# Building the three-part value tables of the first chunk: work moved from GpSimd alone to ScalarE and GpSimd together, with the comparison heads rebalanced

A Trainium2 kernel in raw Bass, reviewed for correctness before it was run.

## The reference

~~~python
import numpy as np
import jax
import jax.numpy as jnp
def _softmax(x, axis=-1):
    return jax.nn.softmax(x, axis=axis)
def _gelu(x):
    return jax.nn.gelu(x, approximate=True)
def _silu(x):
    return jax.nn.silu(x)
def _sigmoid(x):
    return jax.nn.sigmoid(x)
def _layernorm(x, axis=-1, eps=1e-05):
    m = jnp.mean(x, axis=axis, keepdims=True)
    v = jnp.var(x, axis=axis, keepdims=True)
    return (x - m) / jnp.sqrt(v + eps)
def _scatter_add(tgt, idx, src, axis=0):
    return tgt.at[idx].add(src)
def _segment_sum(src, seg, n):
    return jax.ops.segment_sum(src, seg, n)
kernel_name = 'mk_adj_resnorm_d1_adj_r2_649efa'
def setup_inputs(seed: int=0):
    np.random.seed(seed)
    _w = jnp.asarray
    def _rec_inputs():
        import jax
        import jax.numpy as jnp
        _gk = jax.random.key(seed)
        x = -0.000929 + 1 * jax.random.normal(jax.random.fold_in(_gk, 1), (8192, 128), jnp.float32)
        _w = (1.0 + jnp.arange(8192, dtype=jnp.float32)) ** (-0.5)
        _w = _w / _w.mean()
        _pij = jnp.clip(0.00195312 * _w[:, None] * _w[None, :], 0.0, 1.0)
        _a = jax.random.uniform(jax.random.fold_in(_gk, 2), (8192, 8192)) < _pij
        _af = _a.astype(jnp.float32)
        adj = _af
        return (x, adj)
    x, adj = _rec_inputs()
    def _L0_gnn_setup():
        import jax, jax.numpy as jnp
        import numpy as np
        N, IN_DIM, OUT_DIM, HEADS = (2048, 128, 128, 4)
        D_K = OUT_DIM // HEADS
        NEG_SLOPE = 0.2
        key = jax.random.key(seed)
        k1, k2, k3, k4, k5 = jax.random.split(key, 5)
        H = jax.random.normal(k1, (N, IN_DIM), dtype=jnp.float32)
        A = jax.random.randint(k2, (N, N), 0, 2).astype(jnp.float32)
        W = jax.random.normal(k3, (OUT_DIM, IN_DIM), dtype=jnp.float32) * (1.0 / np.sqrt(IN_DIM))
        a_l = jax.random.normal(k4, (HEADS, D_K), dtype=jnp.float32) * 0.1
        a_r = jax.random.normal(k5, (HEADS, D_K), dtype=jnp.float32) * 0.1
        return {'H': H, 'A': A, 'W': W, 'a_l': a_l, 'a_r': a_r}
    _L0_gnn_all = _L0_gnn_setup()
    _L0_gnn_in = {k: v for k, v in _L0_gnn_all.items() if k in ('W', 'a_l', 'a_r')}
    del _L0_gnn_all
    return {'x': x, 'adj': adj, 'L0_gnn_W': _L0_gnn_in['W'], 'L0_gnn_a_l': _L0_gnn_in['a_l'], 'L0_gnn_a_r': _L0_gnn_in['a_r']}
def reference(x, adj, L0_gnn_W, L0_gnn_a_l, L0_gnn_a_r):
    import jax
    import jax.numpy as jnp
    def _L0_gnn_ref(H, A, W, a_l, a_r):
        import jax, jax.numpy as jnp
        import numpy as np
        N, IN_DIM, OUT_DIM, HEADS = (2048, 128, 128, 4)
        D_K = OUT_DIM // HEADS
        NEG_SLOPE = 0.2
        n = H.shape[0]
        A_tilde = A + jnp.eye(n, dtype=A.dtype)
        mask = A_tilde > 0
        Wh = (H @ W.T).reshape(n, HEADS, D_K)
        score_l = jnp.einsum('nhd,hd->nh', Wh, a_l)
        score_r = jnp.einsum('nhd,hd->nh', Wh, a_r)
        e = score_l[:, :, None] + score_r.T[None, :, :]
        e = jnp.where(e >= 0, e, NEG_SLOPE * e)
        e = jnp.where(mask[:, None, :], e, -jnp.inf)
        alpha = jax.nn.softmax(e, axis=2)
        out = jnp.einsum('nhm,mhd->nhd', alpha, Wh).reshape(n, OUT_DIM)
        return jax.nn.elu(out)
    x = _layernorm(x + _L0_gnn_ref(x, adj, L0_gnn_W, L0_gnn_a_l, L0_gnn_a_r), axis=-1)
    return x
_drawn_inputs = setup_inputs
def setup_inputs(seed=0):
    import zlib
    import numpy as np
    out = dict(_drawn_inputs(seed))
    spreads = {}
    factors = {}
    for name, (base, spread) in spreads.items():
        noise = np.random.default_rng([zlib.crc32(name.encode()), seed]).standard_normal(out[name].shape)
        drawn = base * np.exp(spread * noise) if base else spread * noise
        out[name] = jnp.asarray(drawn.astype(out[name].dtype))
    for name, factor in factors.items():
        out[name] = (out[name] * factor).astype(out[name].dtype)
    return out
~~~

## The kernel before

This version passed the check below.

~~~python
import numpy as np
import concourse.bass as bass
from concourse import mybir
from contextlib import ExitStack
def gat_kernel(nc, x, adj, W, a_l, a_r, out):
    fp32, bf16, fp8, i32 = mybir.dt.float32, mybir.dt.bfloat16, mybir.dt.float8e4, mybir.dt.int32
    ALU, ACT, AX = mybir.AluOpType, mybir.ActivationFunctionType, mybir.AxisListType
    P = 128
    N, D = x.shape
    H, DK = a_l.shape
    SLOPE, EPS = 0.2, 1e-5
    NT = N // P
    J = 4
    CN = J * P
    NCH = N // CN
    PAIRS = 4
    TURNS = NCH // 2
    CP = PAIRS * TURNS
    E = DK + 1
    S3 = 3 * E
    ITEMS = H * J * 2
    PB = 512 // S3
    BANKS = -(-ITEMS // PB)
    DW = D + 2 * H
    BIG = 2.0 ** 100
    ONE8 = 0x38383838
    SHARED = 5216
    VSLOTS = PAIRS
    def on_scalar(t, k, i):
        if isinstance(t, int) and t == 0:
            return H // 2 + (1 if (k, i) in FIRST_EXTRA else 0)
        return H // 2 + (1 if (k, i) in EXTRA else 0)
    FIRST_EXTRA = ((0, 0), (1, 0), (2, 0), (3, 0))
    EXTRA = ((1, 0),)
    ctx = ExitStack()
    with ctx:
        def sb(name, shape, dt):
            return ctx.enter_context(nc.sbuf_tensor(name, shape, dt))
        def sem(name):
            return ctx.enter_context(nc.semaphore(name))
        l_dram = nc.dram_tensor("l_scratch", [NCH, H * J, P], fp32, kind="Internal").ap()
        vtab = sb("vtab", [P, NT, 2 * H * S3], bf16)
        abuf = sb("abuf", [P, 2, J, CN], fp32)
        lrow = sb("lrow", [P, 2, H, CN], fp32)
        MB = H * 2 * CN // 4
        MC = (H - 1) * 2 * CN // 4
        VB = 2 * 2 * H * S3 // 2
        work = sb("work", [P, 4 * MB + 2 * MC + 4 * VB], fp32)
        wh = vtab[:, :, 0:2 * DW].bitcast(fp32)
        bmask = work[:, 0:4 * MB].bitcast(fp8).rearrange("p (s h n) -> p s h n", s=4, h=H)
        cmask = work[:, 4 * MB:4 * MB + 2 * MC].bitcast(fp8).rearrange("p (s h n) -> p s h n", s=2, h=H - 1)
        vring = work[:, 4 * MB + 2 * MC:4 * MB + 2 * MC + 4 * VB].bitcast(bf16).rearrange("p (s i e) -> p s i e", s=4, i=2)
        amask = sb("amask", [P, 4, 2 * CN], fp8)
        identf = sb("identf", [P, P], fp32)
        identb = sb("identb", [P, P], bf16)
        w_nat = sb("w_nat", [P, P], fp32)
        w_t = sb("w_t", [P, DW], fp32)
        acol = sb("acol", [P, 2], fp32)
        ablk = sb("ablk", [P, 2 * H], fp32)
        shared = sb("shared", [P, SHARED], fp32)
        used = {"early": 0, "late": 0}
        def carve(when, shape):
            size = int(np.prod(shape))
            at = used[when]
            used[when] += size
            assert used[when] <= SHARED
            names = [f"d{i}" for i in range(len(shape))]
            return shared[:, at:at + size].rearrange(f"p ({' '.join(names)}) -> p {' '.join(names)}",
                                                     **dict(zip(names, shape)))
        def early(*shape):
            return carve("early", shape)
        def late(*shape):
            return carve("late", shape)
        xs = early(4, J, P)
        x_t = early(2, CN)
        used["early"] = (VSLOTS + 2) * 2 * H * 2 * E
        vv = early(NT, H, 2)
        rmax1 = sb("rmax1", [P, H], fp32)
        rmax = sb("rmax", [P, H], fp32)
        rtab = sb("rtab", [P, NT, 2 * H], fp32)
        rring = sb("rring", [P, PAIRS, 2, 2 * H], fp32)
        dr = early(NT, H)
        tl = early(NT, H)
        um = early(2, NT, H)
        lcols = early(NT * H)
        l_t = early(2, P)
        uu = sb("uu", [P, NCH, ITEMS], fp32)
        used["early"] = 0
        vf = early(VSLOTS, 2 * H * 2, E)
        vr = early(2, 2 * H * 2, E)
        acc = late(ITEMS, E)
        dn = sb("dn", [P, ITEMS], fp32)
        den = sb("den", [P, ITEMS // 2], fp32)
        rden = sb("rden", [P, ITEMS // 2], fp32)
        wgt = sb("wgt", [P, ITEMS], fp32)
        pm = late(ITEMS, DK)
        ov = late(J, P)
        mn = late(J, P)
        em = late(J, P)
        zz = late(J, P)
        assert used["late"] >= (VSLOTS + 2) * 2 * H * 2 * E + NT * H * 2
        xr = late(J, P)
        st = sb("st", [P, J, 6], fp32)
        mv = sb("mv", [P, J, 2], fp32)
        epsc = sb("epsc", [P, 2 * J], fp32)
        vrs = sb("vrs", [P, J], fp32)
        yout = late(J, P)
        psum = ctx.enter_context(nc.psum_tensor("psum", [P, BANKS, 512], fp32))
        trp = ctx.enter_context(nc.psum_tensor("trp", [P, 2, CN], bf16))
        consts_zero, consts, w_in, a_in = sem("consts_zero"), sem("consts"), sem("w_in"), sem("a_in")
        w_tr, w_copied, ablk_done, wa_done, wt_done = (sem(s) for s in ("w_tr", "w_copied", "ablk_done", "wa_done", "wt_done"))
        x_in = [sem(f"x_in{s}") for s in range(4)]
        x_tr, x_copied, wh_done, wh_copied = sem("x_tr"), sem("x_copied"), sem("wh_done"), sem("wh_copied")
        rmax1_done, rmax_done, tab_step, tab_done = sem("rmax1_done"), sem("rmax_done"), sem("tab_step"), sem("tab_done")
        exp_done, l_tr, l_copied, l_stored = sem("exp_done"), sem("l_tr"), sem("l_copied"), sem("l_stored")
        v_prod, v_hi, v_rest, v_mid, v_lo = (sem(s) for s in ("v_prod", "v_hi", "v_rest", "v_mid", "v_lo"))
        part_step, v_late = sem("part_step"), sem("v_late")
        a_loaded = [sem("a_loaded0"), sem("a_loaded1")]
        diag_done, tr_done, evac_done = sem("diag_done"), sem("tr_done"), sem("evac_done")
        v_in = [sem(f"v_in{k}") for k in range(PAIRS)]
        r_ready = sem("r_ready")
        lrow_in, cmp_act, cmp_dve = sem("lrow_in"), sem("cmp_act"), sem("cmp_dve")
        b_ready, c_ready, mm_done, bank_free = sem("b_ready"), sem("c_ready"), sem("mm_done"), sem("bank_free")
        amask_used = sem("amask_used")
        acc_read, dn_step, w_ready = bank_free, sem("dn_step"), sem("w_ready")
        pool_step, mn_ready, em_ready, zz_ready, z_step = (sem(s) for s in ("pool_step", "mn_ready", "em_ready", "zz_ready", "z_step"))
        mv_ready, y_ready, y_stored, xr_in = sem("mv_ready"), sem("y_ready"), sem("y_stored"), sem("xr_in")
        passed = {str(e): sem(f"passed{i}") for i, e in enumerate(
            (nc.sync.engine, nc.tensor.engine, nc.scalar.engine, nc.vector.engine, nc.gpsimd.engine))}
        POOL_STEPS = 5
        block = ctx.enter_context(nc.Block())
        def wait(eng, s, value):
            if not (isinstance(value, int) and value <= 0):
                eng.wait_ge(s, value)
        def repeat(eng, count, body):
            body(0)
            with eng.Fori(1, count) as i:
                body(i)
        def is_zero(c):
            return isinstance(c, int) and c == 0
        def settle(eng):
            eng.sem_inc(passed[str(eng.engine)], 1)
        def group_of(c, t, s):
            return (c + 2 * t + s) & (NCH - 1)
        @block.sync
        def _(sp):
            sp.dma_start(w_nat[:, :], W[:, :]).then_inc(w_in, 16)
            sp.dma_start(acol[:, 0:1], a_l.rearrange("h (k o) -> (h k) o", o=1)).then_inc(a_in, 16)
            sp.dma_start(acol[:, 1:2], a_r.rearrange("h (k o) -> (h k) o", o=1)).then_inc(a_in, 16)
            def x_groups(i):
                for s in range(4):
                    g = 4 * i + s
                    wait(sp, x_tr, g - 3)
                    settle(sp)
                    src = x[bass.ds(g * CN, CN), :].rearrange("(j p) d -> p j d", p=P)
                    sp.dma_start(xs[:, s], src).then_inc(x_in[s], 16)
            def a_group(c, t, s):
                q = NCH * c + 2 * t + s
                wait(sp, tr_done, 2 * (q - 1))
                settle(sp)
                col = group_of(c, t, s) * CN
                src = adj[bass.ds(c * CN, CN), bass.ds(col, CN)].rearrange("(j p) m -> p j m", p=P)
                sp.dma_start(abuf[:, s], src).then_inc(a_loaded[s], 16)
            def load_lrow(c):
                src = l_dram[bass.ds(c, 1)].rearrange("o i p -> o (i p)").to_broadcast([P, H * CN])
                dst = lrow[:, bass.ds(c & 1, 1)].rearrange("q o h n -> q (o h n)")
                sp.dma_start(dst, src).then_inc(lrow_in, 16)
            def loads(c, t):
                for s in range(2):
                    a_group(c, t, s)
            def rest_of_chunk(c, first):
                with sp.Fori(1, 3) as t:
                    loads(c, t)
                wait(sp, cmp_act, CP * c)
                wait(sp, cmp_dve, CP * c)
                if not first:
                    settle(sp)
                load_lrow((c + 1) & (NCH - 1))
                wait(sp, zz_ready, c)
                if first:
                    sp.wait_ge(exp_done, 4)
                settle(sp)
                sp.dma_start(xr[:, :], x[bass.ds(c * CN, CN), :].rearrange("(j p) d -> p j d", p=P)).then_inc(xr_in, 16)
                if not first:
                    sp.wait_ge(y_ready, c)
                    settle(sp)
                    store_y(c - 1)
                with sp.Fori(3, TURNS) as t:
                    loads(c, t)
            def store_y(c):
                sp.dma_start(out[bass.ds(c * CN, CN), :].rearrange("(j p) d -> p j d", p=P), yout[:, :]).then_inc(y_stored, 16)
            repeat(sp, NCH // 4, x_groups)
            a_group(0, 0, 0)
            a_group(0, 0, 1)
            sp.wait_ge(l_copied, 1)
            sp.dma_start(l_dram.rearrange("(a c) i p -> (c i) a p", a=2), l_t[:, :]).then_inc(l_stored, 16)
            sp.wait_ge(l_stored, 16)
            load_lrow(0)
            rest_of_chunk(0, True)
            with sp.Fori(1, NCH) as c:
                loads(c, 0)
                rest_of_chunk(c, False)
            for s in range(2):
                sp.wait_ge(tr_done, 2 * (NCH * NCH - 1 + s))
                sp.dma_start(abuf[:, s], adj[0:CN, 0:CN].rearrange("(j p) m -> p j m", p=P)).then_inc(a_loaded[s], 16)
            sp.wait_ge(y_ready, NCH)
            store_y(NCH - 1)
            sp.wait_ge(y_stored, 16 * NCH)
        @block.tensor
        def _(pe):
            pe.wait_ge(consts, 2)
            pe.wait_ge(w_in, 16)
            nc.tensor.transpose(psum[:, BANKS - 1, 0:P], w_nat[:, :], identf[:, :]).then_inc(w_tr, 1)
            pe.wait_ge(ablk_done, 1)
            nc.tensor.matmul(psum[:, BANKS - 2, 0:2 * H], w_nat[:, :], ablk[:, :], start=True, stop=True).then_inc(wa_done, 1)
            pe.wait_ge(wt_done, 2)
            def project(g, s):
                pe.wait_ge(x_copied, g + 1)
                wait(pe, wh_copied, 2 * (g - 1))
                for j in range(J):
                    last = nc.tensor.matmul(psum[:, 2 + 2 * (s % 2) + j // 2, (j % 2) * DW:(j % 2 + 1) * DW],
                                            x_t[:, s % 2, j * P:(j + 1) * P], w_t[:, :], start=(j % 2 == 0), stop=True,
                                            skip_group_check=True)
                last.then_inc(wh_done, 1)
            def project_groups(i):
                for s in range(4):
                    g = 4 * i + s
                    pe.wait_ge(x_in[s], 16 * (i + 1))
                    wait(pe, x_copied, g - 1)
                    for j in range(J):
                        last = nc.tensor.transpose(psum[:, s % 2, j * P:(j + 1) * P], xs[:, s, j], identf[:, :])
                    last.then_inc(x_tr, 1)
                    if not (is_zero(i) and s == 0):
                        project(g - 1, s - 1)
            repeat(pe, NCH // 4, project_groups)
            project(NCH - 1, NCH - 1)
            pe.wait_ge(tab_step, 1)
            for a in range(2):
                last = nc.tensor.transpose(psum[:, BANKS - 1, a * P:(a + 1) * P], lcols[:, a * P:(a + 1) * P], identf[:, :])
            last.then_inc(l_tr, 1)
            def transposes(c, t, k):
                q = 4 * (TURNS * c + t) + k
                kk, tt = k % 4, t + k // 4
                s = kk // 2
                if kk % 2 == 0:
                    pe.wait_ge(a_loaded[s], 16 * (TURNS * c + tt + 1))
                if kk == 0:
                    pe.wait_ge(diag_done, ((TURNS * c + tt) >> 3) + 1)
                wait(pe, evac_done, q)
                for i in range(2):
                    m = (2 * (kk % 2) + i) * P
                    for j in range(J):
                        block_hi = abuf[:, s, j, m:m + P].bitcast(bf16)[:, 1::2]
                        last = nc.tensor.transpose(trp[:, i, j * P:(j + 1) * P], block_hi, identb[:, :])
                last.then_inc(tr_done, 1)
            def products(c, t, k, first_turn):
                q = 4 * (TURNS * c + t) + k
                pe.wait_ge(v_in[k], 16 * (TURNS * c + t + 1))
                def product(mask, i, b, h, j, v):
                    item = (b * H + h) * J + j
                    bank, at = item // PB, item % PB
                    opens = first_turn and k == 0 and i == 0 and at == 0
                    if opens and not isinstance(c, int):
                        pe.wait_ge(bank_free, BANKS * (c - 1) + bank + 1)
                        settle(pe)
                    col = (h * 2 + v) * S3
                    return nc.tensor.matmul(psum[:, bank, at * S3:(at + 1) * S3],
                                            mask[:, i * CN + j * P:i * CN + (j + 1) * P], vring[:, k, i, col:col + S3],
                                            start=opens, stop=True, skip_group_check=True)
                pe.wait_ge(b_ready, q + 1)
                settle(pe)
                for i in range(2):
                    for h in range(H):
                        for j in range(J):
                            product(bmask[:, k, h], i, 0, h, j, 0)
                    for j in range(J):
                        product(bmask[:, k, 0], i, 1, 0, j, 1)
                    for j in range(J):
                        last = product(amask[:, k], i, 1, 0, j, 1)
                last.then_inc(amask_used, 1)
                transposes(c, t, k + 4)
                pe.wait_ge(c_ready, q + 1)
                settle(pe)
                for i in range(2):
                    for h in range(1, H):
                        for j in range(J):
                            last = product(cmask[:, k % 2, h - 1], i, 1, h, j, 1)
                last.then_inc(mm_done, 1)
            def turn(c, t, first_turn):
                for k in range(PAIRS):
                    products(c, t, k, first_turn)
            def chunk(c):
                turn(c, 0, True)
                with pe.Fori(1, TURNS) as t:
                    turn(c, t, False)
            transposes(0, 0, 0)
            transposes(0, 0, 1)
            transposes(0, 0, 2)
            transposes(0, 0, 3)
            pe.wait_ge(wh_copied, 2 * NCH)
            pe.wait_ge(x_copied, NCH)
            pe.wait_ge(l_copied, 1)
            chunk(0)
            with pe.Fori(1, NCH) as c:
                chunk(c)
        @block.scalar
        def _(act):
            def copy_wh(i):
                for s in range(2):
                    g = 2 * i + s
                    act.wait_ge(wh_done, g + 1)
                    for b in range(2):
                        nc.scalar.copy(wh[:, bass.ds(g * J + 2 * b, 2), :],
                                       psum[:, 2 + 2 * s + b, 0:2 * DW].rearrange("p (t w) -> p t w", w=DW)).then_inc(wh_copied, 1)
            repeat(act, NCH // 2, copy_wh)
            act.wait_ge(tab_step, 3)
            for b, scale in enumerate((1.0, SLOPE)):
                nc.scalar.activation(vv[:, :, :, b], dr[:, :, :], ACT.Exp, scale=scale).then_inc(exp_done, 1)
            act.wait_ge(tab_done, 1)
            for b in range(2):
                nc.scalar.activation(uu.rearrange("p c (b h j) -> p c j b h", h=H, b=2)[:, :, :, b],
                                     um[:, b].rearrange("p (c j) h -> p c j h", j=J), ACT.Exp).then_inc(exp_done, 1)
            def part(g, e, ready, src, done):
                dst = vtab[:, 2 * g:2 * g + 2, :].rearrange("p t (i e) -> p (t i) e", e=S3)
                act.wait_ge(ready, g + 1)
                nc.scalar.copy(dst[:, :, e:e + E], src).then_inc(done, 1)
            for g in range(VSLOTS):
                part(g, 0, v_prod, vf[:, g], v_hi)
                if g > 0:
                    part(g - 1, E, v_rest, vr[:, (g - 1) % 2], v_mid)
            part(VSLOTS - 1, E, v_rest, vr[:, (VSLOTS - 1) % 2], v_mid)
            def evacuate(c, t, k):
                q = 4 * (TURNS * c + t) + k
                act.wait_ge(tr_done, q + 1)
                wait(act, amask_used, q - 3)
                wait(act, c_ready, q - 3)
                settle(act)
                nc.scalar.activation(amask[:, k % 4], trp.rearrange("p i n -> p (i n)"), ACT.Sign,
                                     scale=-1.0, saturate=False).then_inc(evac_done, 1)
            def compare(c, parity, t, k):
                q = 4 * (TURNS * c + t) + k
                t, k = t + k // PAIRS, k % PAIRS
                wait(act, mm_done, q - 3)
                act.wait_ge(r_ready, 2 * (TURNS * c + t) + k // 2 + 1)
                settle(act)
                if is_zero(c):
                    if isinstance(q, int) and q < VSLOTS:
                        act.wait_ge(v_lo, q + 1)
                    else:
                        act.wait_ge(v_late, q + 1 - VSLOTS)
                        settle(act)
                tile = group_of(c, t, k // 2) * J + 2 * (k % 2)
                act.dma_start(vring[:, k].rearrange("p i e -> p (i e)"),
                              vtab[:, bass.ds(tile, 2)].rearrange("p i e -> p (i e)")).then_inc(v_in[k], 16)
                for i in range(2):
                    for h in range(on_scalar(t, k, i)):
                        last = nc.scalar.activation(bmask[:, k, h, i * CN:(i + 1) * CN], lrow[:, parity, h], ACT.Relu,
                                                    bias=rring[:, k, i, H + h:H + h + 1], scale=BIG, saturate=False)
                last.then_inc(cmp_act, 1)
            def turn(c, parity, t, first=False, last=False):
                for k in range(PAIRS):
                    evacuate(c, t, k + 2)
                    if not (last and k == PAIRS - 1):
                        compare(c, parity, t, k + 1)
                    if first and k == 2 and not is_zero(c):
                        elu_exp(c)
            def elu_exp(c):
                act.wait_ge(mn_ready, c)
                nc.scalar.activation(em[:, :], mn[:, :], ACT.Exp).then_inc(em_ready, 1)
            def chunk(c, parity):
                act.wait_ge(lrow_in, 16 * (c + 1))
                compare(c, parity, 0, 0)
                turn(c, parity, 0, first=True)
                with act.Fori(1, TURNS - 1) as t:
                    turn(c, parity, t)
                turn(c, parity, TURNS - 1, last=True)
            act.wait_ge(tab_done, 2)
            evacuate(0, 0, 0)
            evacuate(0, 0, 1)
            chunk(0, 0)
            with act.Fori(1, NCH - 1, 2) as c:
                chunk(c, 1)
                chunk(c + 1, 0)
            chunk(NCH - 1, 1)
            evacuate(NCH - 1, TURNS - 1, PAIRS + 2)
            elu_exp(NCH)
        @block.vector
        def _(dve):
            dve.wait_ge(consts_zero, 1)
            dve.wait_ge(a_in, 32)
            for h in range(H):
                last = nc.vector.tensor_copy(ablk[h * DK:(h + 1) * DK, h:h + H + 1:H], acol[h * DK:(h + 1) * DK, :])
            last.then_inc(ablk_done, 1)
            dve.wait_ge(w_tr, 1)
            nc.vector.tensor_copy(w_t[:, 0:P], psum[:, BANKS - 1, 0:P]).then_inc(wt_done, 1)
            dve.wait_ge(wa_done, 1)
            nc.vector.tensor_copy(w_t[:, P:DW], psum[:, BANKS - 2, 0:2 * H]).then_inc(wt_done, 1)
            def copy_xt(i):
                for s in range(2):
                    g = 2 * i + s
                    dve.wait_ge(x_tr, g + 1)
                    wait(dve, wh_done, g - 1)
                    nc.vector.tensor_copy(x_t[:, s], psum[:, s, :]).then_inc(x_copied, 1)
            repeat(dve, NCH // 2, copy_xt)
            dve.wait_ge(wh_copied, 2 * NCH)
            l_all, r_all = wh[:, :, D:D + H], wh[:, :, D + H:DW]
            nc.vector.tensor_copy(lcols.rearrange("p (c h j) -> p c h j", h=H, j=J),
                                  l_all.rearrange("p (c j) h -> p c h j", j=J)).then_inc(tab_step, 1)
            nc.vector.tensor_reduce(rmax1[:, :], r_all.rearrange("p t h -> p h t"), AX.X, ALU.max).then_inc(rmax1_done, 1)
            nc.vector.tensor_scalar(rtab[:, :, 0:H], r_all, -1.0, None, ALU.mult).then_inc(tab_step, 1)
            nc.vector.tensor_scalar(rtab[:, :, H:2 * H], r_all, BIG, None, ALU.mult)
            dve.wait_ge(rmax_done, 1)
            r_top = rmax.rearrange("p (o h) -> p o h", o=1).to_broadcast([P, NT, H])
            nc.vector.tensor_tensor(dr[:, :, :], r_all, r_top, ALU.subtract).then_inc(tab_step, 1)
            nc.vector.tensor_tensor(tl[:, :, :], l_all, r_top, ALU.add).then_inc(tab_step, 1)
            dve.wait_ge(tab_step, 4)
            nc.vector.tensor_scalar(um[:, 0], tl[:, :, :], 1.0 - SLOPE, 0.0, ALU.mult, ALU.min)
            nc.vector.tensor_scalar(um[:, 1], tl[:, :, :], SLOPE - 1.0, 0.0, ALU.mult, ALU.min).then_inc(tab_done, 1)
            dve.wait_ge(l_tr, 1)
            nc.vector.tensor_copy(l_t.rearrange("p a n -> p (a n)"), psum[:, BANKS - 1, 0:2 * P]).then_inc(l_copied, 1)
            def lowest(g):
                dst = vtab[:, 2 * g:2 * g + 2, :].rearrange("p t (i e) -> p (t i) e", e=S3)
                dve.wait_ge(v_mid, g + 1)
                nc.vector.tensor_tensor(dst[:, :, 2 * E:S3], vr[:, g % 2], dst[:, :, E:2 * E], ALU.subtract).then_inc(v_lo, 1)
            for g in range(VSLOTS):
                dst = vtab[:, 2 * g:2 * g + 2, :].rearrange("p t (i e) -> p (t i) e", e=S3)
                dve.wait_ge(v_hi, g + 1)
                wait(dve, v_lo, g - 1)
                nc.vector.tensor_tensor(vr[:, g % 2], vf[:, g], dst[:, :, 0:E], ALU.subtract).then_inc(v_rest, 1)
                if g > 0:
                    lowest(g - 1)
            lowest(VSLOTS - 1)
            dve.wait_ge(exp_done, 4)
            minus = uu[:, :, ITEMS // 2:ITEMS // 2 + J]
            nc.vector.tensor_scalar(minus, minus, -1.0, None, ALU.mult)
            nc.vector.memset(epsc[:, 0:J], EPS)
            nc.vector.memset(epsc[:, J:2 * J], -0.5).then_inc(tab_done, 1)
            def words(ap):
                return ap.bitcast(i32)
            def adj_words(k, heads):
                return words(amask[:, k]).rearrange("p (o n) -> p o n", o=1).to_broadcast([P, heads, 2 * CN // 4])
            def compare(c, parity, t, k):
                q = 4 * (TURNS * c + t) + k
                t, k = t + k // PAIRS, k % PAIRS
                wait(dve, mm_done, q - 3)
                dve.wait_ge(r_ready, 2 * (TURNS * c + t) + k // 2 + 1)
                settle(dve)
                for i in range(2):
                    for h in range(on_scalar(t, k, i), H):
                        last = nc.vector.tensor_scalar(bmask[:, k, h, i * CN:(i + 1) * CN], lrow[:, parity, h],
                                                       rring[:, k, i, h:h + 1], None, ALU.is_ge, saturate=False)
                last.then_inc(cmp_dve, 1)
            def mask_b(c, t, k):
                q = 4 * (TURNS * c + t) + k
                dve.wait_ge(evac_done, q + 1)
                dve.wait_ge(cmp_act, q + 1)
                dve.wait_ge(cmp_dve, q + 1)
                nc.vector.scalar_tensor_tensor(words(bmask[:, k]), words(bmask[:, k]), ONE8, adj_words(k, H),
                                               ALU.bitwise_and, ALU.bitwise_and).then_inc(b_ready, 1)
            def mask_c(c, t, k):
                q = 4 * (TURNS * c + t) + k
                dve.wait_ge(b_ready, q + 1)
                wait(dve, mm_done, q - 1)
                nc.vector.scalar_tensor_tensor(words(cmask[:, k % 2]), adj_words(k, H - 1), ONE8, words(bmask[:, k, 1:H]),
                                               ALU.bitwise_and, ALU.bitwise_xor).then_inc(c_ready, 1)
            def take_sums(c):
                dve.wait_ge(mm_done, CP * (c + 1))
                if not (isinstance(c, int) and c == 0):
                    dve.wait_ge(pool_step, POOL_STEPS * c)
                for b in range(BANKS):
                    n = min(PB, ITEMS - b * PB)
                    nc.vector.tensor_reduce(acc[:, b * PB:b * PB + n],
                                            psum[:, b, 0:n * S3].rearrange("p (i s e) -> p i e s", s=3, e=E),
                                            AX.X, ALU.add).then_inc(bank_free, 1)
                dve.wait_ge(bank_free, BANKS * (c + 1))
                u_c = uu[:, c] if isinstance(c, int) else uu[:, bass.ds(c, 1)].rearrange("p o i -> p (o i)")
                nc.vector.tensor_tensor(dn[:, :], acc[:, :, DK], u_c, ALU.mult).then_inc(dn_step, 1)
                dve.wait_ge(dn_step, 3 * c + 1)
                nc.vector.tensor_tensor(den[:, :], dn[:, 0:ITEMS // 2], dn[:, ITEMS // 2:ITEMS], ALU.add).then_inc(dn_step, 1)
                dve.wait_ge(dn_step, 3 * c + 2)
                nc.vector.reciprocal(rden[:, :], den[:, :]).then_inc(dn_step, 1)
                dve.wait_ge(dn_step, 3 * c + 3)
                nc.vector.tensor_tensor(wgt.rearrange("p (b i) -> p b i", b=2), u_c.rearrange("p (b i) -> p b i", b=2),
                                        rden.rearrange("p (o i) -> p o i", o=1).to_broadcast([P, 2, ITEMS // 2]),
                                        ALU.mult).then_inc(w_ready, 1)
            def statistics(c):
                dve.wait_ge(em_ready, c + 1)
                dve.wait_ge(zz_ready, c + 1)
                nc.vector.scalar_tensor_tensor(ov[:, :], em[:, :], -1.0, zz[:, :], ALU.add, ALU.add).then_inc(z_step, 1)
                dve.wait_ge(z_step, 2 * c + 1)
                for j in range(J):
                    last = nc.vector.bn_stats(st[:, j], ov[:, j])
                last.then_inc(z_step, 1)
                dve.wait_ge(z_step, 2 * c + 2)
                settle(dve)
                for j in range(J):
                    last = nc.vector.bn_aggr(mv[:, j], st[:, j])
                last.then_inc(mv_ready, 1)
            def turn(c, parity, t, first=False, last=False):
                for k in range(PAIRS):
                    mask_b(c, t, k)
                    if not (last and k == PAIRS - 1):
                        compare(c, parity, t, k + 1)
                    mask_c(c, t, k)
                    if first and not is_zero(c):
                        if k == 0:
                            take_sums(c - 1)
                        if k == 3:
                            statistics(c - 1)
            def chunk(c, parity):
                dve.wait_ge(lrow_in, 16 * (c + 1))
                compare(c, parity, 0, 0)
                turn(c, parity, 0, first=True)
                with dve.Fori(1, TURNS - 1) as t:
                    turn(c, parity, t)
                turn(c, parity, TURNS - 1, last=True)
            chunk(0, 0)
            with dve.Fori(1, NCH - 1, 2) as c:
                chunk(c, 1)
                chunk(c + 1, 0)
            chunk(NCH - 1, 1)
            take_sums(NCH - 1)
            statistics(NCH - 1)
        @block.gpsimd
        def _(pool):
            nc.gpsimd.memset(ablk[:, :], 0.0).then_inc(consts_zero, 1)
            nc.gpsimd.memset(identf[:, :], 0.0).then_inc(consts_zero, 1)
            pool.wait_ge(consts_zero, 2)
            nc.gpsimd.affine_select(out=identf[:, :], in_=identf[:, :], compare_op=ALU.not_equal, fill=1.0, base=0,
                                    pattern=[[-1, P]], channel_multiplier=1).then_inc(consts, 1)
            pool.wait_ge(consts, 1)
            nc.gpsimd.tensor_copy(identb[:, :], identf[:, :]).then_inc(consts, 1)
            pool.wait_ge(rmax1_done, 1)
            nc.gpsimd.partition_all_reduce(rmax[:, :], rmax1[:, :], P, bass.bass_isa.ReduceOp.max).then_inc(rmax_done, 1)
            def weigh_wh(g, s, b):
                v4 = vf[:, s].rearrange("p (t h b) e -> p t h b e", t=2, b=2)
                w3 = wh[:, bass.ds(2 * g, 2), 0:D].rearrange("p t (h d) -> p t h d", h=H)
                vb = vv[:, bass.ds(2 * g, 2), :, b].rearrange("p t (h o) -> p t h o", o=1).to_broadcast([P, 2, H, DK])
                nc.gpsimd.tensor_tensor(v4[:, :, :, b, 0:DK], w3, vb, ALU.mult)
            def weigh_one(g, s):
                nc.gpsimd.tensor_copy(vf[:, s, :, DK],
                                      vv[:, bass.ds(2 * g, 2)].rearrange("p t h b -> p (t h b)")).then_inc(v_prod, 1)
            def product(g, s):
                weigh_wh(g, s, 0)
                weigh_wh(g, s, 1)
                weigh_one(g, s)
            def add_diagonal(c):
                pool.wait_ge(a_loaded[0], 16 * (TURNS * c + 1))
                row = abuf[:, 0].rearrange("p j n -> p (j n)")
                diag = bass.AP(row.tensor, row.offset, [row.ap[0], [CN + P, J], [1, P]])
                nc.gpsimd.tensor_tensor(diag, diag, identf.rearrange("p (o n) -> p o n", o=1).to_broadcast([P, J, P]),
                                        ALU.add).then_inc(diag_done, 1)
            def scores_of(c, t, groups=(0, 1)):
                for s in groups:
                    free = 4 * (TURNS * c + t) + 2 * s - 2
                    wait(pool, cmp_act, free)
                    wait(pool, cmp_dve, free)
                    settle(pool)
                    nc.gpsimd.tensor_copy(rring[:, 2 * s:2 * s + 2].rearrange("p k i w -> p (k i w)"),
                                          rtab[:, bass.ds(group_of(c, t, s) * J, J)].rearrange("p i w -> p (i w)")).then_inc(r_ready, 1)
            def split_turn(t, first):
                if first:
                    pool.wait_ge(v_rest, VSLOTS)
                else:
                    pool.wait_ge(v_late, VSLOTS * (t - 1))
                    settle(pool)
                product(VSLOTS * t, 0)
                if first:
                    pool.wait_ge(v_lo, VSLOTS)
                for k in range(VSLOTS):
                    g = VSLOTS * t + k
                    done = 3 * (g - VSLOTS)
                    dst = vtab[:, bass.ds(2 * g, 2), :].rearrange("p t (i e) -> p (t i) e", e=S3)
                    hi, mid, lo = (dst[:, :, p * E:(p + 1) * E] for p in range(3))
                    ahead = k < VSLOTS - 1
                    pool.wait_ge(v_prod, g + 1)
                    nc.gpsimd.tensor_copy(hi, vf[:, k]).then_inc(part_step, 1)
                    if ahead:
                        weigh_wh(g + 1, k + 1, 0)
                    pool.wait_ge(part_step, done + 1)
                    settle(pool)
                    nc.gpsimd.tensor_tensor(vr[:, k % 2], vf[:, k], hi, ALU.subtract).then_inc(part_step, 1)
                    if ahead:
                        weigh_wh(g + 1, k + 1, 1)
                    pool.wait_ge(part_step, done + 2)
                    settle(pool)
                    nc.gpsimd.tensor_copy(mid, vr[:, k % 2]).then_inc(part_step, 1)
                    if ahead:
                        weigh_one(g + 1, k + 1)
                    pool.wait_ge(part_step, done + 3)
                    settle(pool)
                    nc.gpsimd.tensor_tensor(lo, vr[:, k % 2], mid, ALU.subtract).then_inc(v_late, 1)
                    if k % 2 == 0:
                        scores_of(0, t, (k // 2,))
            def weigh_sums(c):
                base = POOL_STEPS * c
                pool.wait_ge(w_ready, c + 1)
                nc.gpsimd.tensor_tensor(pm[:, :], acc[:, :, 0:DK],
                                        wgt.rearrange("p (i o) -> p i o", o=1).to_broadcast([P, ITEMS, DK]),
                                        ALU.mult).then_inc(pool_step, 1)
                pool.wait_ge(pool_step, base + 1)
                p2 = pm.rearrange("p (b h j) d -> p b h j d", h=H, b=2)
                nc.gpsimd.tensor_tensor(ov.rearrange("p j (h d) -> p h j d", h=H), p2[:, 0], p2[:, 1],
                                        ALU.add).then_inc(pool_step, 1)
                pool.wait_ge(pool_step, base + 2)
                settle(pool)
                nc.gpsimd.tensor_scalar(mn[:, :], ov[:, :], 0.0, None, ALU.min).then_inc(mn_ready, 1)
                pool.wait_ge(mn_ready, c + 1)
                nc.gpsimd.tensor_tensor(zz[:, :], ov[:, :], mn[:, :], ALU.subtract).then_inc(pool_step, 1)
                pool.wait_ge(pool_step, base + 3)
                pool.wait_ge(xr_in, 16 * (c + 1))
                nc.gpsimd.tensor_tensor(zz[:, :], zz[:, :], xr[:, :], ALU.add).then_inc(zz_ready, 1)
            def normalise(c):
                base = POOL_STEPS * c
                pool.wait_ge(mv_ready, c + 1)
                nc.gpsimd.tensor_tensor(vrs[:, :], mv[:, :, 1], epsc[:, 0:J], ALU.add).then_inc(pool_step, 1)
                pool.wait_ge(pool_step, base + 4)
                nc.gpsimd.tensor_tensor(vrs[:, :], vrs[:, :], epsc[:, J:2 * J], ALU.pow)
                nc.gpsimd.tensor_tensor(pm[:, 0:J * P // DK].rearrange("p (j g) d -> p j (g d)", j=J), ov[:, :],
                                        mv[:, :, 0:1].to_broadcast([P, J, P]), ALU.subtract).then_inc(pool_step, 1)
                pool.wait_ge(pool_step, base + 5)
                if not (isinstance(c, int) and c == 0):
                    pool.wait_ge(y_stored, 16 * c)
                nc.gpsimd.tensor_tensor(yout[:, :], pm[:, 0:J * P // DK].rearrange("p (j g) d -> p j (g d)", j=J),
                                        vrs.rearrange("p (j o) -> p j o", o=1).to_broadcast([P, J, P]),
                                        ALU.mult).then_inc(y_ready, 1)
            add_diagonal(0)
            pool.wait_ge(exp_done, 2)
            for g in range(VSLOTS):
                product(g, g)
            pool.wait_ge(tab_done, 1)
            scores_of(0, 0)
            split_turn(1, True)
            with pool.Fori(2, TURNS) as t:
                split_turn(t, False)
            add_diagonal(1)
            with pool.Fori(1, NCH) as c:
                scores_of(c, 0)
                scores_of(c, 1, (0,))
                weigh_sums(c - 1)
                scores_of(c, 1, (1,))
                normalise(c - 1)
                with pool.Fori(2, TURNS) as t:
                    scores_of(c, t)
                add_diagonal(c + 1)
            weigh_sums(NCH - 1)
            normalise(NCH - 1)
_INS = ['x', 'adj', 'L0_gnn_W', 'L0_gnn_a_l', 'L0_gnn_a_r']
_OUTS = [((8192, 128), 'float32')]
def kernel(**inputs):
    import numpy as _np
    import concourse.bacc as _bacc
    from concourse import mybir as _mybir
    from concourse.bass_utils import run_bass_kernel_spmd as _run
    nc = _bacc.Bacc("TRN2", target_bir_lowering=False, num_devices=1)
    arrays, args = {}, []
    for name in _INS:
        a = _np.ascontiguousarray(inputs[name])
        arrays[f"in_{name}_dram"] = a
        args.append(nc.dram_tensor(f"in_{name}_dram", a.shape, _mybir.dt.from_np(a.dtype), kind="ExternalInput").ap())
    for i, (shape, dtype) in enumerate(_OUTS):
        dt = _mybir.dt.from_np(_np.dtype(dtype))
        args.append(nc.dram_tensor(f"out_{i}_dram", shape, dt, kind="ExternalOutput").ap())
    gat_kernel(nc, *args)
    r = _run(nc, [arrays], core_ids=[0])
    got = tuple(r.results[0][f"out_{i}_dram"] for i in range(len(_OUTS)))
    return got[0]
~~~

## The change

During chunk 0, GpSimd used to make the high, middle and low bf16 parts of table pairs 4 to 31 alone. ScalarE now makes the high and middle parts between its evacuations and comparisons, while GpSimd makes the fp32 products, the residuals and the low parts. The semaphores `v_prod`, `v_hi`, `v_rest`, `v_mid` and `v_lo` carry on from the first four pairs, so `part_step` and `v_late` go away. To make room on ScalarE, VectorE takes some more comparison heads in chunk 0.

~~~diff
--- before.py
+++ after.py
@@ -25,14 +25,21 @@
     BIG = 2.0 ** 100
     ONE8 = 0x38383838
     SHARED = 5216
     VSLOTS = PAIRS
-    def on_scalar(t, k, i):
-        if isinstance(t, int) and t == 0:
+    def on_scalar(c, t, k, i):
+        if is_zero(c) and not is_last(t):
+            return H // 2 - (1 if (k, i) in TABLES_FEWER else 0)
+        if is_zero(t):
             return H // 2 + (1 if (k, i) in FIRST_EXTRA else 0)
         return H // 2 + (1 if (k, i) in EXTRA else 0)
+    TABLES_FEWER = ((0, 1), (1, 1), (2, 1))
     FIRST_EXTRA = ((0, 0), (1, 0), (2, 0), (3, 0))
     EXTRA = ((1, 0),)
+    def is_zero(c):
+        return isinstance(c, int) and c == 0
+    def is_last(t):
+        return isinstance(t, int) and t == TURNS - 1
     ctx = ExitStack()
     with ctx:
         def sb(name, shape, dt):
             return ctx.enter_context(nc.sbuf_tensor(name, shape, dt))
@@ -113,9 +120,8 @@
         x_tr, x_copied, wh_done, wh_copied = sem("x_tr"), sem("x_copied"), sem("wh_done"), sem("wh_copied")
         rmax1_done, rmax_done, tab_step, tab_done = sem("rmax1_done"), sem("rmax_done"), sem("tab_step"), sem("tab_done")
         exp_done, l_tr, l_copied, l_stored = sem("exp_done"), sem("l_tr"), sem("l_copied"), sem("l_stored")
         v_prod, v_hi, v_rest, v_mid, v_lo = (sem(s) for s in ("v_prod", "v_hi", "v_rest", "v_mid", "v_lo"))
-        part_step, v_late = sem("part_step"), sem("v_late")
         a_loaded = [sem("a_loaded0"), sem("a_loaded1")]
         diag_done, tr_done, evac_done = sem("diag_done"), sem("tr_done"), sem("evac_done")
         v_in = [sem(f"v_in{k}") for k in range(PAIRS)]
         r_ready = sem("r_ready")
@@ -135,10 +141,8 @@
         def repeat(eng, count, body):
             body(0)
             with eng.Fori(1, count) as i:
                 body(i)
-        def is_zero(c):
-            return isinstance(c, int) and c == 0
         def settle(eng):
             eng.sem_inc(passed[str(eng.engine)], 1)
         def group_of(c, t, s):
             return (c + 2 * t + s) & (NCH - 1)
@@ -319,17 +323,21 @@
             act.wait_ge(tab_done, 1)
             for b in range(2):
                 nc.scalar.activation(uu.rearrange("p c (b h j) -> p c j b h", h=H, b=2)[:, :, :, b],
                                      um[:, b].rearrange("p (c j) h -> p c j h", j=J), ACT.Exp).then_inc(exp_done, 1)
-            def part(g, e, ready, src, done):
-                dst = vtab[:, 2 * g:2 * g + 2, :].rearrange("p t (i e) -> p (t i) e", e=S3)
+            def part(g, s, e, ready, src, done):
+                dst = vtab[:, bass.ds(2 * g, 2), :].rearrange("p t (i e) -> p (t i) e", e=S3)
                 act.wait_ge(ready, g + 1)
                 nc.scalar.copy(dst[:, :, e:e + E], src).then_inc(done, 1)
+            def upper(g, s):
+                part(g, s, 0, v_prod, vf[:, s], v_hi)
+            def middle(g, s):
+                part(g, s, E, v_rest, vr[:, s % 2], v_mid)
             for g in range(VSLOTS):
-                part(g, 0, v_prod, vf[:, g], v_hi)
+                upper(g, g)
                 if g > 0:
-                    part(g - 1, E, v_rest, vr[:, (g - 1) % 2], v_mid)
-            part(VSLOTS - 1, E, v_rest, vr[:, (VSLOTS - 1) % 2], v_mid)
+                    middle(g - 1, g - 1)
+            middle(VSLOTS - 1, VSLOTS - 1)
             def evacuate(c, t, k):
                 q = 4 * (TURNS * c + t) + k
                 act.wait_ge(tr_done, q + 1)
                 wait(act, amask_used, q - 3)
@@ -343,26 +351,28 @@
                 wait(act, mm_done, q - 3)
                 act.wait_ge(r_ready, 2 * (TURNS * c + t) + k // 2 + 1)
                 settle(act)
                 if is_zero(c):
-                    if isinstance(q, int) and q < VSLOTS:
-                        act.wait_ge(v_lo, q + 1)
-                    else:
-                        act.wait_ge(v_late, q + 1 - VSLOTS)
-                        settle(act)
+                    act.wait_ge(v_lo, q + 1)
+                    settle(act)
                 tile = group_of(c, t, k // 2) * J + 2 * (k % 2)
                 act.dma_start(vring[:, k].rearrange("p i e -> p (i e)"),
                               vtab[:, bass.ds(tile, 2)].rearrange("p i e -> p (i e)")).then_inc(v_in[k], 16)
                 for i in range(2):
-                    for h in range(on_scalar(t, k, i)):
+                    for h in range(on_scalar(c, t, k, i)):
                         last = nc.scalar.activation(bmask[:, k, h, i * CN:(i + 1) * CN], lrow[:, parity, h], ACT.Relu,
                                                     bias=rring[:, k, i, H + h:H + h + 1], scale=BIG, saturate=False)
                 last.then_inc(cmp_act, 1)
             def turn(c, parity, t, first=False, last=False):
                 for k in range(PAIRS):
+                    q = PAIRS * t + k
+                    if is_zero(c) and not (isinstance(q, int) and (q == 0 or q + 3 >= CP)):
+                        middle(q + 3, (k + 3) % PAIRS)
                     evacuate(c, t, k + 2)
                     if not (last and k == PAIRS - 1):
                         compare(c, parity, t, k + 1)
+                    if is_zero(c) and not last:
+                        upper(q + 4, k)
                     if first and k == 2 and not is_zero(c):
                         elu_exp(c)
             def elu_exp(c):
                 act.wait_ge(mn_ready, c)
@@ -445,9 +455,9 @@
                 wait(dve, mm_done, q - 3)
                 dve.wait_ge(r_ready, 2 * (TURNS * c + t) + k // 2 + 1)
                 settle(dve)
                 for i in range(2):
-                    for h in range(on_scalar(t, k, i), H):
+                    for h in range(on_scalar(c, t, k, i), H):
                         last = nc.vector.tensor_scalar(bmask[:, k, h, i * CN:(i + 1) * CN], lrow[:, parity, h],
                                                        rring[:, k, i, h:h + 1], None, ALU.is_ge, saturate=False)
                 last.then_inc(cmp_dve, 1)
             def mask_b(c, t, k):
@@ -557,42 +567,28 @@
                     wait(pool, cmp_dve, free)
                     settle(pool)
                     nc.gpsimd.tensor_copy(rring[:, 2 * s:2 * s + 2].rearrange("p k i w -> p (k i w)"),
                                           rtab[:, bass.ds(group_of(c, t, s) * J, J)].rearrange("p i w -> p (i w)")).then_inc(r_ready, 1)
-            def split_turn(t, first):
-                if first:
-                    pool.wait_ge(v_rest, VSLOTS)
-                else:
-                    pool.wait_ge(v_late, VSLOTS * (t - 1))
+            def make_tables(t, first=False, last=False):
+                for k in range(PAIRS):
+                    g = PAIRS * t + k
+                    if not (first and k == 0):
+                        lowest(g - 1, (k - 1) % PAIRS)
+                    if not (last and k == PAIRS - 1):
+                        pool.wait_ge(v_rest, g - 2)
+                        product(g + 1, (k + 1) % PAIRS)
+                    dst = vtab[:, bass.ds(2 * g, 2), :].rearrange("p t (i e) -> p (t i) e", e=S3)
+                    pool.wait_ge(v_hi, g + 1)
+                    pool.wait_ge(v_lo, g - 1)
                     settle(pool)
-                product(VSLOTS * t, 0)
-                if first:
-                    pool.wait_ge(v_lo, VSLOTS)
-                for k in range(VSLOTS):
-                    g = VSLOTS * t + k
-                    done = 3 * (g - VSLOTS)
-                    dst = vtab[:, bass.ds(2 * g, 2), :].rearrange("p t (i e) -> p (t i) e", e=S3)
-                    hi, mid, lo = (dst[:, :, p * E:(p + 1) * E] for p in range(3))
-                    ahead = k < VSLOTS - 1
-                    pool.wait_ge(v_prod, g + 1)
-                    nc.gpsimd.tensor_copy(hi, vf[:, k]).then_inc(part_step, 1)
-                    if ahead:
-                        weigh_wh(g + 1, k + 1, 0)
-                    pool.wait_ge(part_step, done + 1)
-                    settle(pool)
-                    nc.gpsimd.tensor_tensor(vr[:, k % 2], vf[:, k], hi, ALU.subtract).then_inc(part_step, 1)
-                    if ahead:
-                        weigh_wh(g + 1, k + 1, 1)
-                    pool.wait_ge(part_step, done + 2)
-                    settle(pool)
-                    nc.gpsimd.tensor_copy(mid, vr[:, k % 2]).then_inc(part_step, 1)
-                    if ahead:
-                        weigh_one(g + 1, k + 1)
-                    pool.wait_ge(part_step, done + 3)
-                    settle(pool)
-                    nc.gpsimd.tensor_tensor(lo, vr[:, k % 2], mid, ALU.subtract).then_inc(v_late, 1)
-                    if k % 2 == 0:
+                    nc.gpsimd.tensor_tensor(vr[:, k % 2], vf[:, k], dst[:, :, 0:E], ALU.subtract).then_inc(v_rest, 1)
+                    if k % 2 == 1:
                         scores_of(0, t, (k // 2,))
+            def lowest(g, s):
+                dst = vtab[:, bass.ds(2 * g, 2), :].rearrange("p t (i e) -> p (t i) e", e=S3)
+                pool.wait_ge(v_mid, g + 1)
+                settle(pool)
+                nc.gpsimd.tensor_tensor(dst[:, :, 2 * E:S3], vr[:, s % 2], dst[:, :, E:2 * E], ALU.subtract).then_inc(v_lo, 1)
             def weigh_sums(c):
                 base = POOL_STEPS * c
                 pool.wait_ge(w_ready, c + 1)
                 nc.gpsimd.tensor_tensor(pm[:, :], acc[:, :, 0:DK],
@@ -629,11 +625,16 @@
             for g in range(VSLOTS):
                 product(g, g)
             pool.wait_ge(tab_done, 1)
             scores_of(0, 0)
-            split_turn(1, True)
-            with pool.Fori(2, TURNS) as t:
-                split_turn(t, False)
+            pool.wait_ge(v_rest, 1)
+            product(VSLOTS, 0)
+            pool.wait_ge(v_lo, VSLOTS)
+            make_tables(1, first=True)
+            with pool.Fori(2, TURNS - 1) as t:
+                make_tables(t)
+            make_tables(TURNS - 1, last=True)
+            lowest(NT // 2 - 1, PAIRS - 1)
             add_diagonal(1)
             with pool.Fori(1, NCH) as c:
                 scores_of(c, 0)
                 scores_of(c, 1, (0,))
~~~

## The check

The check is the build for the chip, then a run in the instruction-level simulator with its race detector on. The run must end, and the outputs must be finite and agree with the reference within bounds. The ways it can end:

A. it passes
B. a data race: two accesses to the same memory (SBUF, PSUM or DRAM) that nothing orders, a PSUM bank conflict among them
C. a semaphore race: a wait that different increments can meet, or an increment or clear that is not ordered with a wait and can change what the wait sees
D. deadlock or hang: instructions wait on each other for ever, whether the build finds the cycle, the simulator stops, or the run times out
E. NaN or inf turns up in an output or on the way
F. wrong values: finite, but they differ from the reference by more than the check allows
G. a read of memory that was never written or still holds another tile's data, or an access out of bounds
H. the build refuses the kernel: no space, an operand or instruction that the hardware rules do not allow, or a check of the builder such as low-precision accumulation
I. the chip stops the program with an error

## The review, before the run

Sizes: 32 table pairs g (CP = 32), `vf` with four slots, `vr` with two, TURNS = 8. Write ScalarE step q = 4t + k of chunk 0. It runs middle(q+3), evacuate(q+2), compare(q+1), upper(q+4).

**Counts.**
- `upper`: 0..3 in the prologue, then q+4 for q = 0..27, which gives 4..31.
- `middle`: 0..3, then q+3 for q = 1..28, which gives 4..31. The guard `q == 0 or q + 3 >= CP` drops exactly q = 0 and q = 29..31.
- `product`: 0..3, then 4, then g+1 for g = 4..30.
- Residual: VectorE 0..3, GpSimd 4..31.
- `lowest`: VectorE 0..3, GpSimd g-1 for g = 5..31, then 31.
- All five semaphores end at 32.

**Two incrementing engines on `v_rest` and `v_lo`.** This is the new shape that deserves suspicion. GpSimd's first increment of either follows `pool.wait_ge(v_lo, VSLOTS)`. VectorE's fourth `v_lo` follows `v_mid` 4, which follows `v_rest` 4. So every VectorE increment precedes every GpSimd one, and each threshold has one possible source.

**vf slots.** product(g+1) overwrites the slot of g-3 after `pool.wait_ge(v_rest, g - 2)`. That residual waited for `v_hi`, so ScalarE's read is over too. No `settle` follows this wait, but `lowest(g - 1, ...)` just before it has waited for `v_mid` ≥ g and settled. In `make_tables` only product(5) lacks that, and the wait for `v_lo` 4 covers it. The Trainium skill page on GpSimd says that consecutive instructions there do not order its cores. Here the residual's read of `vf` goes through `v_hi`, and the low part's read of `vr` through `v_mid`.

**vr slots.** The residual of g waits for `v_lo` ≥ g-1, so lowest(g-2) has read the slot, and middle(g-2) before it. Slot parity agrees in all three callers: (k+3)%4, k and (k-1)%4 modulo 2.

**wh under vtab.** ScalarE overwrites pair g only after `v_prod` ≥ g+1, and `weigh_one` raises that after both `weigh_wh` reads. Products ahead touch other tiles.

**vtab to vring.** In chunk 0 `tile` = 2q. `act.wait_ge(v_lo, q + 1)` with `settle` implies that the high, middle and low parts are all written. Compare(31) waits for 32, so later chunks read a finished table.

**Shared region.** `acc`, `pm`, `ov`, `mn` and `em` lie over `vf`, `vr` and `vv`. `take_sums(0)` waits for `mm_done` 32, which needs the `v_in` of pair 31, which needs `v_lo` 32. ScalarE's new reads lie before that.

**Deadlock, the least trusted place.** ScalarE now waits for GpSimd and GpSimd for ScalarE.
- middle(q+3) needs the residual of q+3. That needs upper(q+3) (step q-1), middle(q+2) (step q-1), and possibly the scores at g = q+2.
- Those scores want `cmp_act` and `cmp_dve` ≥ q-1, that is compare(q-2), from step q-3.
- upper(q+4) needs product(q+4), made at GpSimd step q+3 after lowest(q+2), which needs middle(q+2) again.
- compare(2m), at step 2m-1, needs the scores at g = 2m+1. These need upper(2m+1) and middle(2m), both at step 2m-3.
- Start: upper(4) needs product(4), which needs only `v_rest` 1. middle(4) at step 1 needs upper(4) at step 0.
- End: TensorE wants `diag_done` 2 inside products(28). GpSimd gets there after middle(31), which opens step 28. Nothing before that needs products(28) to finish.

Every edge points back, so there is no cycle.

**rring.** The scores moved from even to odd k. Order stays t then s, and `free` = 4t+2s-2 still covers the last readers of the slot.

**Head split.** ScalarE and VectorE call `on_scalar(c, t, k, i)` with the same normalised arguments and the same loop bounds. When t = 6 rolls over to 7 in the loop, both see a loop value and pick the same branch. The heads partition exactly, and ScalarE always keeps at least one.

**Indices and build.** The largest dynamic tile start is 62, width 2, within 64. Dynamic slices and loop-valued waits of this form already exist in `copy_wh` and the old table code. `lowest`, `is_zero` and `is_last` are defined before they are called.

**Numerics.** The same three-way split, with casts that pairs 0..3 already used.

A 87%, B 4%, C 3%, D 3%, E 0.5%, F 1%, G 0.5%, H 1%, I 0%.
Forecast: A

## The result

The version passed the check.

## Which parts matter

Each of these was run through the same check:

- the change without its part at lines 117 to 140 (from `part_step, v_late = sem("part_step"), sem("v_late")`) of the kernel before: passed the check

## Why

The version passed, so what needs explaining is why the new exchange between ScalarE and GpSimd holds.

**One run with a part left out.** Keeping the declarations of `part_step` and `v_late` and the second `is_zero` also passed. That part is tidying: nothing in the new code uses the two semaphores, and both `is_zero` bodies are the same. The run says nothing about the waits below; those are argued from the code.

**Counts.** ScalarE step q = 4t + k of chunk 0 runs `middle(q + 3, ...)`, evacuate(q+2), compare(q+1), `upper(q + 4, k)`.
- Turn 0 makes middle 4 to 6, the loop 7 to 30, the last turn 31.
- Turn 0 makes upper 4 to 7, the loop 8 to 31.
- With the first four pairs, `v_prod`, `v_hi`, `v_rest`, `v_mid` and `v_lo` each reach 32.

The guard `(q == 0 or q + 3 >= CP)` carries this. Without its first half, middle(3) would run twice and `v_mid` would run one ahead. Without its second half, middle(32) would be called: its slice starts past the 64 tiles, which the build may refuse, and its wait for `v_rest` 33 could never be met (neither was run).

**Two engines on `v_rest` and `v_lo`.** `pool.wait_ge(v_lo, VSLOTS)` stands before `make_tables(1, first=True)`. VectorE's `lowest(3)` is its last increment of either semaphore, so all of VectorE's increments are over when GpSimd's begin. Without that line, the first GpSimd step would wait only for `v_lo` 3. GpSimd's own `lowest(4)` could still not supply the count meant for VectorE's `lowest(3)`: it waits for `v_mid` 5, which ScalarE raises only after its wait for `tab_done` 2, and VectorE raises that after `lowest(3)` (not run).

**Slots.**
- `vr`: the residual of g overwrites the slot of g-2. `lowest(g - 1, ...)` has waited for `v_mid` g (for g = 4 the wait for `v_lo` 4 implies that), so middle(g-2) has read it. `pool.wait_ge(v_lo, g - 1)` says that lowest(g-2) has too. One less there would still leave that second read covered from g = 6 on, since `v_mid` g follows `v_rest` g, raised by the residual of g-1, which stands after lowest(g-2) on GpSimd (not run).
- `vf`: product(g+1) overwrites the slot of g-3. `pool.wait_ge(v_rest, g - 2)` names exactly that residual. The earlier wait for `v_mid` g implies it, and for product(5) the wait for `v_lo` 4 does.
- `wh` lies under `vtab`. ScalarE writes pair g only after `v_prod` g+1, raised by the last of the three product instructions.

**Table to ring to shared region.** `act.wait_ge(v_lo, q + 1)` covers all three parts, since the low part follows `v_mid`, which follows `v_rest` and `v_hi`. `take_sums(0)` writes `acc`, which lies over the first two slots of `vf`, only after `mm_done` 32; `ov`, `mn` and `em`, which lie over `vr`, are written after it. `mm_done` 32 goes back through `v_in` to `v_lo` 32.

**No cycle.** On ScalarE, upper(q+3) stands at the end of step q-1 and middle(q+3) at the start of step q. The residual between them on GpSimd needs upper(q+3), middle(q+2) and at most the scores at g = q+2. Those scores want `cmp_act` and `cmp_dve` at q-1, that is compare(q-2), on both engines in step q-3. VectorE's share needs `mm_done` q-5, hence only products up to q-6. All of this lies before step q.

Had the line read middle(q+4), it would stand before upper(q+4) in the same ScalarE step. ScalarE would wait there for a residual that needs the later instruction, for ever (not run).

**Head split.** Both engines call `on_scalar(c, t, k, i)` after the same normalisation and over the same loop bounds, so the heads still partition.

**Not settled.** No run removed a wait or the head rebalancing, and no timing is shown.

## On a chip

The simulator pass gives no time, so whether ScalarE has room for the moved copies, and whether the change pays, is open; nothing shown settles it. `v_prod` is raised only by the third of three GpSimd instructions, so on a chip it relies on each core finishing them in order. The Trainium skill's TensorE page calls GpSimd strict FIFO within each Q7 core, which supports this, but no chip run is shown.

## The review in hindsight

The forecast was right. What decided it was numbering ScalarE's work by one step q and giving the new cross-engine waits the steps that satisfy them, so that "Every edge points back" could be checked rather than felt. The count of both guards and the closing of the two-engine increments with `pool.wait_ge(v_lo, VSLOTS)` were equally sound.

One gap in the argument is real but harmless. The deadlock part traces the scores' wait to "compare(q-2), from step q-3" and stops there. VectorE's compare also waits for `mm_done`, so the chain runs on through TensorE, `v_in` and back to `v_lo`. That leg ends at products(q-6) and points back too, but the review claimed every edge without listing it.

It also did not say that `pool.wait_ge(v_rest, g - 2)` is implied by the waits before it. It came close, using those waits only to excuse the missing `settle`.

## What to carry to other kernels

When work moves from one engine to two that feed each other inside a loop, number the steps of one engine and write beside each wait the step that satisfies it; a wait whose source stands later on the same engine is a hang. When two engines increment one semaphore in turn, look for a wait that ends the first engine's increments before the second's begin. Count the increments of the first and last trips separately, because guards there decide whether the totals meet. On GpSimd, the Trainium skill's GPSIMD page says consecutive instructions do not order the cores against each other, so look for a semaphore wait wherever one reads partitions that another core wrote.
